# Splitting the constant loads into an early and a late group, each with its own semaphore, and adjusting the waits of the four consuming engines

A Trainium2 kernel in raw Bass for eight cores, reviewed for correctness before it was run.

## The reference

~~~python
import numpy as np
import jax
import jax.numpy as jnp
def _softmax(x, axis=-1):
    return jax.nn.softmax(x, axis=axis)
def _gelu(x):
    return jax.nn.gelu(x, approximate=True)
def _silu(x):
    return jax.nn.silu(x)
def _sigmoid(x):
    return jax.nn.sigmoid(x)
def _layernorm(x, axis=-1, eps=1e-5):
    m = jnp.mean(x, axis=axis, keepdims=True)
    v = jnp.var(x, axis=axis, keepdims=True)
    return (x - m) / jnp.sqrt(v + eps)
def _scatter_add(tgt, idx, src, axis=0):
    return tgt.at[idx].add(src)
def _segment_sum(src, seg, n):
    return jax.ops.segment_sum(src, seg, n)
kernel_name = 'mk_seq_postln_d1_jaxref_2048_a02b2d'
def setup_inputs(seed: int = 0):
    np.random.seed(seed)
    _w = jnp.asarray
    def _L0_attn_setup():
        import jax, jax.numpy as jnp
        import numpy as np
        B, S, D, H = (4, 2048, 2048, 16)
        DH = D // H
        key = jax.random.key(seed)
        ks = jax.random.split(key, 11)
        p = 0.02
        return {'x': jax.random.normal(ks[0], (B, S, D), jnp.float32), 'Wq': jax.random.normal(ks[1], (D, D), jnp.float32) * p, 'bq': jax.random.normal(ks[2], (D,), jnp.float32) * p, 'Wk': jax.random.normal(ks[3], (D, D), jnp.float32) * p, 'bk': jax.random.normal(ks[4], (D,), jnp.float32) * p, 'Wv': jax.random.normal(ks[5], (D, D), jnp.float32) * p, 'bv': jax.random.normal(ks[6], (D,), jnp.float32) * p, 'Wo': jax.random.normal(ks[7], (D, D), jnp.float32) * p, 'bo': jax.random.normal(ks[8], (D,), jnp.float32) * p, 'spiral_weight': jax.random.normal(ks[9], (H,), jnp.float32), 'helix_rotation': jax.random.normal(ks[10], (D,), jnp.float32)}
    _L0_attn_in = _L0_attn_setup()
    def _L0_ffn_setup():
        import jax, jax.numpy as jnp
        import numpy as np
        L, N, E, H, K = (2048, 8, 2048, 8192, 8)
        key = jax.random.key(seed)
        ks = jax.random.split(key, 6)
        return {'x': jax.random.normal(ks[0], (L, N, E), dtype=jnp.float32), 'proj1': jax.random.normal(ks[1], (H, E), dtype=jnp.float32) * 0.02, 'proj1_bias': jax.random.normal(ks[2], (H,), dtype=jnp.float32) * 0.02, 'proj2': jax.random.normal(ks[3], (E, H), dtype=jnp.float32) * 0.02, 'proj2_bias': jax.random.normal(ks[4], (E,), dtype=jnp.float32) * 0.02, 'gate_w': jax.random.normal(ks[5], (E, K), dtype=jnp.float32)}
    _L0_ffn_in = _L0_ffn_setup()
    _d = {
        "L0_attn_x": _L0_attn_in["x"],
        "L0_attn_Wq": _L0_attn_in["Wq"],
        "L0_attn_bq": _L0_attn_in["bq"],
        "L0_attn_Wk": _L0_attn_in["Wk"],
        "L0_attn_bk": _L0_attn_in["bk"],
        "L0_attn_Wv": _L0_attn_in["Wv"],
        "L0_attn_bv": _L0_attn_in["bv"],
        "L0_attn_Wo": _L0_attn_in["Wo"],
        "L0_attn_bo": _L0_attn_in["bo"],
        "L0_attn_spiral_weight": _L0_attn_in["spiral_weight"],
        "L0_attn_helix_rotation": _L0_attn_in["helix_rotation"],
        "L0_ffn_proj1": _L0_ffn_in["proj1"],
        "L0_ffn_proj1_bias": _L0_ffn_in["proj1_bias"],
        "L0_ffn_proj2": _L0_ffn_in["proj2"],
        "L0_ffn_proj2_bias": _L0_ffn_in["proj2_bias"],
        "L0_ffn_gate_w": _L0_ffn_in["gate_w"],
    }
    _x0 = _d["L0_attn_x"]
    _d["L0_attn_x"] = jax.random.normal(jax.random.fold_in(jax.random.key(seed), 1), (4, 2048, 2048), dtype=_x0.dtype)
    del _x0
    return _d
def reference(L0_attn_x, L0_attn_Wq, L0_attn_bq, L0_attn_Wk, L0_attn_bk, L0_attn_Wv, L0_attn_bv, L0_attn_Wo, L0_attn_bo, L0_attn_spiral_weight, L0_attn_helix_rotation, L0_ffn_proj1, L0_ffn_proj1_bias, L0_ffn_proj2, L0_ffn_proj2_bias, L0_ffn_gate_w):
    def _L0_attn_ref(x, Wq, bq, Wk, bk, Wv, bv, Wo, bo, spiral_weight, helix_rotation):
        import jax, jax.numpy as jnp
        import numpy as np
        B, S, D, H = (4, 2048, 2048, 16)
        DH = D // H
        b, s, d = x.shape
        h, dh = (H, d // H)
        q = (x @ Wq.T + bq).reshape(b, s, h, dh)
        k = (x @ Wk.T + bk).reshape(b, s, h, dh)
        v = (x @ Wv.T + bv).reshape(b, s, h, dh)
        rot = helix_rotation.reshape(h, dh)
        q = q * jnp.cos(rot)
        k = k * jnp.sin(rot)
        scores = jnp.einsum('bshd,bthd->bhst', q, k) / np.sqrt(dh).astype(np.float32)
        scores = scores * spiral_weight[None, :, None, None]
        attn = jax.nn.softmax(scores, axis=-1)
        out = jnp.einsum('bhst,bthd->bshd', attn, v).reshape(b, s, d)
        return out @ Wo.T + bo
    def _L0_ffn_ref(x, proj1, proj1_bias, proj2, proj2_bias, gate_w):
        import jax, jax.numpy as jnp
        import numpy as np
        L, N, E, H, K = (2048, 8, 2048, 8192, 8)
        dst = jnp.argmax(jnp.einsum('lne,ek->lnk', x, gate_w), axis=-1)
        h = jax.nn.gelu(jnp.einsum('lne,he->lnh', x, proj1) + proj1_bias, approximate=False)
        out = jnp.einsum('lnh,eh->lne', h, proj2) + proj2_bias
        del dst
        return out
    x = L0_attn_x
    x = _layernorm(x + _L0_attn_ref(x, L0_attn_Wq, L0_attn_bq, L0_attn_Wk, L0_attn_bk, L0_attn_Wv, L0_attn_bv, L0_attn_Wo, L0_attn_bo, L0_attn_spiral_weight, L0_attn_helix_rotation), axis=-1)
    x = _layernorm(x + _L0_ffn_ref(x, L0_ffn_proj1, L0_ffn_proj1_bias, L0_ffn_proj2, L0_ffn_proj2_bias, L0_ffn_gate_w), axis=-1)
    return x
~~~

## The kernel before

This version passed the check below.

Parts that the change does not touch are left out, as marked.

~~~python
import contextlib
import math
import numpy as np
import ml_dtypes
import concourse.bass as bass
import concourse.mybir as mybir
from concourse.bass_utils import run_bass_kernel_spmd
F32 = mybir.dt.float32
BF16 = mybir.dt.bfloat16
AF = mybir.ActivationFunctionType
ALU = mybir.AluOpType
AX = mybir.AxisListType
BF = ml_dtypes.bfloat16
PI = math.pi
RSQRT_DH = 1.0 / math.sqrt(128.0)
EPS = 1e-5
NRING = 6
G_P2 = 64
def ring(n):
    return n % NRING
def ring_full(n):
    return 16 * (n // NRING + 1)
PER_STEP = 10
# ... lines 24 to 27 left out
WO_DONE = [(1, 2, 3, 4)] * 2 + [(3, 4, 1, 2)] + [(1, 2, 3, 4)] * 5
TR_BANK = [4, 6, 0, 4, 0, 4, 0, 4]
def build():
    nc = bass.Bass("TRN2", target_bir_lowering=False)
    xtc = nc.dram_tensor("xtc", [16, 128, 2048], F32, kind="ExternalInput").ap()
    xn = nc.dram_tensor("xn", [1024, 2048], F32, kind="ExternalInput").ap()
    wqt = nc.dram_tensor("wqt", [16, 128, 2048], F32, kind="ExternalInput").ap()
    wkt = nc.dram_tensor("wkt", [16, 128, 2048], F32, kind="ExternalInput").ap()
    wvc = nc.dram_tensor("wvc", [16, 128, 2048], F32, kind="ExternalInput").ap()
    won = nc.dram_tensor("won", [16, 128, 2048], F32, kind="ExternalInput").ap()
    p1t = nc.dram_tensor("p1t", [64, 128, 2048], F32, kind="ExternalInput").ap()
    p2n = nc.dram_tensor("p2n", [4, 16, 128, 2048], F32, kind="ExternalInput").ap()
    bq2 = nc.dram_tensor("bq2", [128, 16], F32, kind="ExternalInput").ap()
    bk2 = nc.dram_tensor("bk2", [128, 16], F32, kind="ExternalInput").ap()
    bvr = nc.dram_tensor("bvr", [1, 2048], F32, kind="ExternalInput").ap()
    bor = nc.dram_tensor("bor", [1, 2048], F32, kind="ExternalInput").ap()
    b2r = nc.dram_tensor("b2r", [1, 2048], F32, kind="ExternalInput").ap()
    b1b = nc.dram_tensor("b1b", [128, 64], F32, kind="ExternalInput").ap()
    helix2 = nc.dram_tensor("helix2", [128, 16], F32, kind="ExternalInput").ap()
    spiralr = nc.dram_tensor("spiralr", [1, 16], F32, kind="ExternalInput").ap()
    ones_sq = nc.dram_tensor("ones_sq", [128, 128], BF16, kind="ExternalInput").ap()
    ident = nc.dram_tensor("ident", [128, 128], BF16, kind="ExternalInput").ap()
    onesf = nc.dram_tensor("onesf", [128, 128], F32, kind="ExternalInput").ap()
    pick8 = nc.dram_tensor("pick8", [128, 8], F32, kind="ExternalInput").ap()
    x1_scr = nc.dram_tensor("x1_scr", [1024, 2048], F32, kind="Internal").ap()
    r2_scr = nc.dram_tensor("r2_scr", [1024, 512], F32, kind="Internal").ap()
    out = nc.dram_tensor("out", [1024, 2048], F32, kind="ExternalOutput").ap()
    with contextlib.ExitStack() as ctx:
        def sbuf(name, shape, dt, **kw):
            return ctx.enter_context(nc.sbuf_tensor(name, shape, dt, **kw))
        def sem(name):
            return ctx.enter_context(nc.semaphore(name))
        H = sbuf("H", [128, 65536], BF16, is_transpose_dest=True)
        X = sbuf("X", [128, 16384], BF16)
        W = sbuf("W", [128, NRING * 2048], BF16)
        wslab = [W[:, i * 2048:(i + 1) * 2048] for i in range(NRING)]
        b2_bc = sbuf("b2_bc", [128, 2048], F32)
        bo_bc = sbuf("bo_bc", [128, 2048], F32)
        ident_sb = sbuf("ident_sb", [128, 128], BF16)
        ln_st = [sbuf(f"ln_st{i}", [128, 24], F32) for i in range(8)]
        ln_mv = [sbuf(f"ln_mv{i}", [128, 2], F32) for i in range(8)]
        ln_sd = [sbuf(f"ln_sd{i}", [128, 1], F32) for i in range(8)]
        ln_rs = [sbuf(f"ln_rs{i}", [128, 1], F32) for i in range(8)]
        ln_nm = [sbuf(f"ln_nm{i}", [128, 1], F32) for i in range(8)]
        eps_sb = sbuf("eps_sb", [128, 1], F32)
        pool_a = [H[:, 49152 + i * 1024:49152 + (i + 1) * 1024] for i in range(16)]
        kbuf = [X[:, i * 2048:(i + 1) * 2048] for i in range(2)]
        qbuf = [X[:, 4096 + i * 1024:5120 + i * 1024] for i in range(2)]
        pbuf = [X[:, 6144 + i * 1024:7168 + i * 1024] for i in range(3)]
        acc = X[:, 9216:11264].bitcast(F32)
        rec = X[:, 11264:13312].bitcast(F32)
        avraw = X[:, 13312:15360].bitcast(F32)
        sq_q = X[:, 15360:16384]
        hl = b2_bc[:, 0:1024].bitcast(BF16)
        bv_bc = [b2_bc[:, 1024 + i * 512:1536 + i * 512] for i in range(2)]
        wo_sb = ([H[:, 32768 + i * 2048:32768 + (i + 1) * 2048] for i in range(4)]
                 + [H[:, i * 2048:(i + 1) * 2048] for i in range(12)])
        xb = [H[:, 24576:28672].bitcast(F32), H[:, 28672:32768].bitcast(F32),
              W[:, 8192:12288].bitcast(F32)]
        x1bf = [H[:, 40960 + i * 2048:40960 + (i + 1) * 2048] for i in range(2)]
        hid = [H[:, i * 1024:(i + 1) * 1024] for i in range(64)]
        x1ld = [bo_bc[:, i * 512:(i + 1) * 512] for i in range(4)]
        r2a = [X[:, 8192 + i * 1024:9216 + i * 1024].bitcast(F32) for i in range(8)]
        p2_late = [H[:, 16384 + i * 2048:16384 + (i + 1) * 2048] for i in range(4)]
        r2 = [[H[:, i * 1024:(i + 1) * 1024].bitcast(F32) for i in range(8)],
              [X[:, i * 1024:(i + 1) * 1024].bitcast(F32) for i in range(8)],
              [X[:, 8192 + i * 1024:9216 + i * 1024].bitcast(F32) for i in range(8)],
              [H[:, 8192 + i * 1024:9216 + i * 1024].bitcast(F32) for i in range(8)]]
        helix_sb = sbuf("helix_sb", [128, 16], F32)
        t_a = sbuf("t_a", [128, 16], F32)
        t_b = sbuf("t_b", [128, 16], F32)
        w_sb = sbuf("w_sb", [128, 16], F32)
        cw_sb = sbuf("cw_sb", [128, 16], F32)
        sinv = sbuf("sinv", [128, 16], F32)
        cosv = sbuf("cosv", [128, 16], F32)
        qsc = sbuf("qsc", [128, 16], F32)
        bqs = sbuf("bqs", [128, 16], F32)
        bks = sbuf("bks", [128, 16], F32)
        bq2_sb = sbuf("bq2_sb", [128, 16], F32)
        bk2_sb = sbuf("bk2_sb", [128, 16], F32)
        b1_sb = sbuf("b1_sb", [128, 64], F32)
        spiral_bc = sbuf("spiral_bc", [128, 16], F32)
        ones_sq_sb = sbuf("ones_sq_sb", [128, 128], BF16)
        onesf_sb = sbuf("onesf_sb", [128, 128], F32)
        pick8_sb = sbuf("pick8_sb", [128, 8], F32)
        nmax = sbuf("nmax", [128, 2], F32)
        nsel = sbuf("nsel", [128, 8], F32)
        nbc = sbuf("nbc", [128, 2], F32)
        nprod = sbuf("nprod", [128, 1], F32)
        nroot = sbuf("nroot", [128, 1], F32)
        half_sb = sbuf("half_sb", [128, 1], F32)
        warm = sbuf("warm", [128, 1], F32)
        neg_b = sbuf("neg_b", [128, 16], F32)
        ps = ctx.enter_context(nc.psum_tensor("ps", [128, 4096], F32))
        bank = [ps[:, i * 512:(i + 1) * 512] for i in range(8)]
        pair = [ps[:, 0:1024], ps[:, 1024:2048]]
        ps_av = ps[:, 2048:3072]
        s_bias = sem("s_bias")
        s_bv = [sem("s_bv0"), sem("s_bv1")]
        s_b2 = sem("s_b2")
        s_x = [sem(f"s_x{i}") for i in range(16)]
        s_wk, s_wq = sem("s_wk"), sem("s_wq")
        s_wv = [sem(f"s_wv{i}") for i in range(4)]
        s_w = [sem(f"s_w{i}") for i in range(NRING)]
        s_wo = [sem(f"s_wo{i}") for i in range(16)]
        s_wl = [sem(f"s_wl{i}") for i in range(4)]
        s_xb = [sem(f"s_xb{i}") for i in range(3)]
        s_x1w = [sem(f"s_x1w{i}") for i in range(3)]
        s_x1r = [sem(f"s_x1r{i}") for i in range(4)]
        s_r2w = sem("s_r2w")
        s_r2r = sem("s_r2r")
        s_out = sem("s_out")
        pe_k, pe_q, pe_v = sem("pe_k"), sem("pe_q"), sem("pe_v")
        pe_nsum, pe_nall = sem("pe_nsum"), sem("pe_nall")
        pe_sc, pe_av, pe_den = sem("pe_sc"), sem("pe_av"), sem("pe_den")
        pe_wo, pe_tr = sem("pe_wo"), sem("pe_tr")
        pe_f1, pe_p2, pe_f2 = sem("pe_f1"), sem("pe_p2"), sem("pe_f2")
        a_trig, a_k, a_q = sem("a_trig"), sem("a_k"), sem("a_q")
        a_ksq, a_qsq, a_exp = sem("a_ksq"), sem("a_qsq"), sem("a_exp")
        a_av, a_den = sem("a_av"), sem("a_den")
        a_sd1, a_x1 = sem("a_sd1"), sem("a_x1")
        a_xt, a_gelu, a_sd2 = sem("a_xt"), sem("a_gelu"), sem("a_sd2")
        a_out = sem("a_out")
        d_trig, d_const, d_v = sem("d_trig"), sem("d_const"), sem("d_v")
        d_nsel, d_nprod = sem("d_nsel"), sem("d_nprod")
        d_acc, d_hl, d_norm = sem("d_acc"), sem("d_hl"), sem("d_norm")
        d_r1 = sem("d_r1")
        d_mv1, d_x1bf = sem("d_mv1"), sem("d_x1bf")
        d_r2, d_mv2, d_nm2 = sem("d_r2"), sem("d_mv2"), sem("d_nm2")
        d_out = sem("d_out")
        g_root, g_negb = sem("g_root"), sem("g_negb")
        g_bo, g_out = sem("g_bo"), sem("g_out")
        def x_t(c, i):
            return H[:, c * 8192 + i * 512:c * 8192 + (i + 1) * 512]
        def v_blk(c, b):
            o = 32768 + (c % 2) * 8192 + b * 512
            return H[:, o:o + 512]
        def half(i, n=1024):
            return slice(i * n, (i + 1) * n)
        block = ctx.enter_context(nc.Block())
        @block.sync
        def _(e):
            for dst, src in ((helix_sb, helix2), (bk2_sb, bk2), (bq2_sb, bq2),
                             (ones_sq_sb, ones_sq), (onesf_sb, onesf),
                             (pick8_sb, pick8), (b1_sb, b1b), (ident_sb, ident)):
                e.dma_start(out=dst[:], in_=src[:]).then_inc(s_bias, 16)
            e.dma_start(out=spiral_bc[:], in_=spiralr.to_broadcast([128, 16]),
                        ).then_inc(s_bias, 16)
            e.dma_start(out=bo_bc[:], in_=bor.to_broadcast([128, 2048])).then_inc(s_bias, 16)
            for c in range(4):
                if c >= 2:
                    e.wait_ge(d_v, 16 * (c - 1))
                e.dma_start(out=bv_bc[c % 2],
                            in_=bvr[:, half(c, 512)].to_broadcast([128, 512]),
                            ).then_inc(s_bv[c % 2], 16)
            e.wait_ge(pe_v, 64)
            e.wait_ge(pe_q, 32)
            for s in (2, 0, 1):
                e.dma_start(out=xb[s], in_=xn[s * 128:(s + 1) * 128, :]).then_inc(s_xb[s], 16)
            e.wait_ge(d_v, 64)
            e.wait_ge(pe_den, 16)
            e.dma_start(out=b2_bc[:], in_=b2r.to_broadcast([128, 2048])).then_inc(s_b2, 16)
            for s in range(8):
                e.wait_ge(a_x1, s + 1)
                e.dma_start(out=x1_scr[s * 128:(s + 1) * 128, :],
                            in_=xb[s % 3]).then_inc(s_x1w[s % 3], 16)
                if s + 3 < 8:
                    e.wait_ge(s_x1w[s % 3], 16 * (s // 3 + 1))
                    e.dma_start(out=xb[s % 3],
                                in_=xn[(s + 3) * 128:(s + 4) * 128, :],
                                ).then_inc(s_xb[s % 3], 16)
            e.wait_ge(s_x1w[0], 48)
            e.wait_ge(s_x1w[1], 48)
            e.wait_ge(s_x1w[2], 32)
            def x1_load(n):
                p, s = divmod(n, 8)
                e.dma_start(out=x1ld[n % 4],
                            in_=x1_scr[s * 128:(s + 1) * 128, half(p, 512)],
                            ).then_inc(s_x1r[n % 4], 16)
            for n in range(4):
                x1_load(n)
            for n in range(24):
                e.wait_ge(d_r2, n + 1)
                x1_load(n + 4)
                if n < 8:
                    e.dma_start(out=r2_scr[n * 128:(n + 1) * 128, :],
                                in_=r2a[n]).then_inc(s_r2w, 16)
            e.wait_ge(s_r2w, 128)
            e.wait_ge(pe_p2, 50)
            for s in range(8):
                e.dma_start(out=r2[0][s], in_=r2_scr[s * 128:(s + 1) * 128, :],
                            ).then_inc(s_r2r, 16)
            for s in range(8):
                rows = slice(s * 128, (s + 1) * 128)
                if s < 4:
                    e.wait_ge(d_r2, 25 + s)
                    x1_load(28 + s)
                e.wait_ge(d_out, s + 1)
                e.dma_start(out=out[rows, 1536:2048], in_=r2[3][s]).then_inc(s_out, 16)
                e.wait_ge(a_out, 2 * s + 1)
                e.dma_start(out=out[rows, 0:512], in_=r2[0][s]).then_inc(s_out, 16)
                e.wait_ge(g_out, s + 1)
                e.dma_start(out=out[rows, 1024:1536], in_=r2[2][s]).then_inc(s_out, 16)
                e.wait_ge(a_out, 2 * s + 2)
                e.dma_start(out=out[rows, 512:1024], in_=r2[1][s]).then_inc(s_out, 16)
            e.wait_ge(s_out, 512)
        @block.gpsimd
        def _(e):
            def load(dst, src, done):
                e.dma_start(out=dst, in_=src, max_dma_last_dim=8192).then_inc(done, 16)
            load(wslab[0], wkt[0], s_wk)
            for g in range(4):
                load(H[:, half(g, 2048)], xtc[g], s_x[g])
                load(wslab[2 + g], wvc[g], s_wv[g])
            load(wslab[1], wqt[0], s_wq)
            for i in range(4, 16):
                load(H[:, half(i, 2048)], xtc[i], s_x[i])
            for h in range(16):
                if h < 15:
                    e.wait_ge(pe_k, 4 * (h + 1))
                    load(wslab[0], wkt[h + 1], s_wk)
                    e.wait_ge(pe_q, 2 * (h + 1))
                    load(wslab[1], wqt[h + 1], s_wq)
                e.wait_ge(d_nprod, h + 1)
                e.tensor_tensor(nroot[:], nprod[:], half_sb[:], ALU.pow).then_inc(g_root, 1)
                e.wait_ge(g_root, h + 1)
                e.tensor_single_scalar(neg_b[:, h:h + 1], nroot[:], -1.0,
                                       ALU.mult).then_inc(g_negb, 1)
                if h % 4 == 0 and h < 12:
                    e.wait_ge(pe_v, 4 * h + 16)
                    for g in range(4):
                        load(wslab[2 + g], wvc[h + 4 + g], s_wv[g])
                if h == 12:
                    e.wait_ge(pe_av, 192)
                    for d in range(4):
                        load(wo_sb[d], won[d], s_wo[d])
            e.wait_ge(pe_v, 64)
            e.wait_ge(pe_q, 32)
            for d in range(4, 16):
                load(wo_sb[d], won[d], s_wo[d])
            def add_bo(s):
                e.wait_ge(s_xb[s % 3], 16 * (s // 3 + 1))
                e.tensor_add(xb[s % 3], xb[s % 3], bo_bc[:]).then_inc(g_bo, 1)
            def slab(n, src):
                load(wslab[ring(n)], src, s_w[ring(n)])
            e.wait_ge(s_bias, 160)
            for s in range(3):
                add_bo(s)
            e.wait_ge(pe_k, 64)
            for n in range(4):
                slab(n, p1t[n])
            for s in range(3, 8):
                add_bo(s)
            e.wait_ge(s_x1w[2], 32)
            for n in range(4, 6):
                slab(n, p1t[n])
            for n in range(6, 64):
                e.wait_ge(pe_f1, n - 5)
                slab(n, p1t[n])
            for n in range(60):
                if n < 6:
                    e.wait_ge(pe_f1, 59 + n)
                else:
                    e.wait_ge(pe_p2, n - 5)
                slab(G_P2 + n, p2n[n // 16][n % 16])
            e.wait_ge(pe_p2, 54)
            for i in range(4):
                e.dma_start(out=p2_late[i], in_=p2n[3][12 + i],
                            max_dma_last_dim=8192).then_inc(s_wl[i], 16)
            for s in range(8):
                e.wait_ge(d_nm2, s + 1)
                e.tensor_scalar(r2[2][s], r2[2][s], ln_rs[s][:], ln_nm[s][:],
                                ALU.mult, ALU.add).then_inc(g_out, 1)
        @block.tensor
        def _(t):
            def k_mm(c, i, b):
                return t.matmul(bank[b], wslab[0][:, half(i, 128)], x_t(c, i),
                                start=(i == 0), stop=(i == 15))
            def q_mm(c, i, b):
                return t.matmul(bank[b], wslab[1][:, half(i, 128)], x_t(c, i),
                                start=(i == 0), stop=(i == 15))
            def v_mm(blk, i, b):
                return t.matmul(bank[b], x_t(blk // 4, i)[:, half(blk % 4, 128)],
                                wslab[2 + i // 4][:, half(i % 4, 512)],
                                start=(i == 0), stop=(i == 15))
            def norm_sums(h, dst):
                t.wait_ge(a_ksq, 2 * (h + 1))
                t.wait_ge(a_qsq, h + 1)
                for c in range(4):
                    t.matmul(dst[32 * c:32 * c + 32, 0:512], ones_sq_sb[:, 0:32],
                             hl[:, half(c, 512)], start=True, stop=True)
                for c in range(2):
                    ins = t.matmul(dst[64 * c:64 * c + 64, 512:1024],
                                   ones_sq_sb[:, 0:64], sq_q[:, half(c, 512)],
                                   start=True, stop=True)
                ins.then_inc(pe_nsum, 1)
            def norm_all(h, dst):
                t.wait_ge(d_nsel, h + 1)
                t.matmul(dst[:, 0:8], onesf_sb[:], nsel[:], start=True,
                         stop=True).then_inc(pe_nall, 1)
            for g in range(4):
                t.wait_ge(s_x[g], 16)
                if g == 0:
                    t.wait_ge(s_wk, 16)
                for i in range(4 * g, 4 * g + 4):
                    ins = k_mm(0, i, 0)
                if g == 3:
                    ins.then_inc(pe_k, 1)
                t.wait_ge(s_wv[g], 16)
                for b in range(4):
                    for i in range(4 * g, 4 * g + 4):
                        ins = v_mm(b, i, 2 + b)
                    if g == 3:
                        ins.then_inc(pe_v, 1)
            t.wait_ge(s_wq, 16)
            for i in range(16):
                ins = q_mm(0, i, 1)
            ins.then_inc(pe_q, 1)
            for g in range(4):
                t.wait_ge(s_x[4 + g], 16)
                for i in range(4 * g, 4 * g + 4):
                    ins = k_mm(1, i, 6)
                if g == 3:
                    ins.then_inc(pe_k, 1)
                for i in range(4 * g, 4 * g + 4):
                    ins = q_mm(1, i, 7)
                if g == 3:
                    ins.then_inc(pe_q, 1)
                for b, to in ((4, 0), (5, 2), (6, 3), (7, 1)):
                    if g == 0:
                        if to == 0:
                            t.wait_ge(a_k, 1)
                        elif to == 1:
                            t.wait_ge(a_q, 1)
                        else:
                            t.wait_ge(d_v, to - 1)
                    for i in range(4 * g, 4 * g + 4):
                        ins = v_mm(b, i, to)
                    if g == 3:
                        ins.then_inc(pe_v, 1)
            for c in (2, 3):
                if c == 2:
                    t.wait_ge(d_v, 3)
                else:
                    t.wait_ge(d_v, 11)
                for i in range(16):
                    if i % 4 == 0:
                        t.wait_ge(s_x[4 * c + i // 4], 16)
                    ins = k_mm(c, i, 2 + c)
                ins.then_inc(pe_k, 1)
                for b in range(4 * c, 4 * c + 4):
                    if b == 8:
                        t.wait_ge(d_v, 4)
                    elif b == 9:
                        t.wait_ge(a_k, 3)
                    elif b == 13:
                        t.wait_ge(a_k, 4)
                    elif b == 12:
                        t.wait_ge(d_v, 12)
                    else:
                        t.wait_ge(d_v, b - 1)
                    for i in range(16):
                        ins = v_mm(b, i, 4 + (b + c + 1) % 2)
                    ins.then_inc(pe_v, 1)
                    if b == 13:
                        t.wait_ge(d_v, 7)
                        norm_sums(0, pair[1])
                    if b == 14:
                        norm_all(0, pair[1])
            def filler(h, u):
                j, i = divmod(u, 16)
                b = 6 + j % 2
                if i == 0:
                    if j < 2:
                        if h == 0:
                            t.wait_ge((a_k, a_q)[j], 2)
                        elif h <= 12:
                            t.wait_ge(d_v, 4 * h + 15 + j)
                        else:
                            t.wait_ge(a_q, 2 * h + 1 + j)
                    elif j < 6:
                        t.wait_ge(a_k, 4 * (h + 1) + j - 1)
                    elif j < 8:
                        t.wait_ge(a_q, 2 * (h + 1) + j - 5)
                    else:
                        t.wait_ge(d_v, 16 + 4 * h + j - 7)
                if u == 0:
                    t.wait_ge(s_wk, 16 * (h + 2))
                if u == 64:
                    t.wait_ge(s_wq, 16 * (h + 2))
                if j == 6 and h % 4 == 0 and i % 4 == 0:
                    t.wait_ge(s_wv[i // 4], 16 * (h // 4 + 2))
                if j < 4:
                    ins = k_mm(j, i, b)
                elif j < 6:
                    ins = q_mm(j - 4, i, b)
                else:
                    ins = v_mm(4 * (h % 4) + j - 6, i, b)
                if i == 15:
                    ins.then_inc(pe_k if j < 4 else pe_q if j < 6 else pe_v, 1)
            def fill(h, u0, u1):
                for u in range(u0, min(u1, 16 * jobs(h))):
                    filler(h, u)
            def p_v(n):
                h, tc = divmod(n, 16)
                t.wait_ge(a_exp, n + 1)
                if tc == 0:
                    if h % 4 == 0:
                        t.wait_ge(d_v, 4 * h + 16)
                    if h > 0:
                        t.wait_ge(a_av, h)
                for sc in range(2):
                    ins = t.matmul(bank[4 + sc], v_blk(h // 4, tc)[:, half(h % 4, 128)],
                                   pbuf[n % 3][:, half(sc, 512)],
                                   start=(tc == 0), stop=(tc == 15))
                ins.then_inc(pe_av, 1)
            def denom(h, dst):
                t.wait_ge(d_hl, h + 1)
                for sc in range(2):
                    for part in range(2):
                        ins = t.matmul(dst[:, half(sc, 512)], ones_sq_sb[:],
                                       hl[:, half(2 * part + sc, 512)],
                                       start=(part == 0), stop=(part == 1))
                ins.then_inc(pe_den, 1)
            for h in range(16):
                t.wait_ge(a_k, 4 * (h + 1))
                t.wait_ge(a_q, 2 * (h + 1))
                for tc in range(16):
                    n = 16 * h + tc
                    k = turn(h, tc)
                    if n == 0:
                        t.wait_ge(d_v, 8)
                    elif n == 1:
                        t.wait_ge(d_nprod, 1)
# ... lines 462 to 490 left out
            def transposes(s, b0):
                t.wait_ge(d_x1bf, s + 1)
                for k in range(2):
                    dst = bank[b0 + k].bitcast(BF16)
                    for i in range(8):
                        c = (k * 8 + i) * 128
                        ins = t.transpose(dst[:, i * 128:(i + 1) * 128],
                                          x1bf[s % 2][:, c:c + 128], ident_sb[:])
                    ins.then_inc(pe_tr, 1)
            def wo_mm(s, d, c):
# ... lines 501 to 603 left out
        def _(a):
# ... lines 605 to 646 left out
            k_out(0, 2)
            k_out(0, 3)
            k_square(0, 1)
            for h in range(16):
                for tc in range(16):
                    n = 16 * h + tc
                    if tc == 0:
                        a.wait_ge(g_negb, h + 1)
                    if n >= 3:
                        a.wait_ge(pe_av, n - 2)
                        a.wait_ge(d_acc, n - 2)
                    a.wait_ge(pe_sc, n + 1)
                    a.activation(out=pbuf[n % 3], in_=pair[turn(h, tc) % 2], func=AF.Exp,
                                 bias=neg_b[:, h:h + 1]).then_inc(a_exp, 1)
                    if tc == 0 and h > 0:
                        p_v_out(h - 1)
                    if tc == 2 and h > 0:
                        denom_out(h - 1, pair[(turn(h, 2) + 1) % 2])
                    if h < 15:
                        for j in range(6):
                            if tc == (16 * j + 15) // PER_STEP:
                                if j < 4:
                                    k_out(h + 1, j)
                                else:
                                    q_out(h + 1, j - 4)
                        if tc == 7:
                            k_square(h + 1, 0)
                        if tc == 8:
                            k_square(h + 1, 1)
                        if tc == 10:
                            q_square(h + 1)
            p_v_out(15)
            denom_out(15, pair[(turn(15, 15) + 1) % 2])
            def xt_copy(s):
                for k in range(2):
                    a.wait_ge(pe_tr, 2 * s + k + 1)
                    a.activation(
                        out=X[:, k * 8192:(k + 1) * 8192].rearrange(
                            "p (i c) -> p i c", c=1024)[:, :, half(s, 128)],
                        in_=bank[TR_BANK[s] + k].bitcast(BF16).rearrange(
                            "p (i c) -> p i c", c=128),
                        func=AF.Copy).then_inc(a_xt, 1)
            for s in range(8):
                if s > 2:
                    xt_copy(s - 1)
                a.wait_ge(d_mv1, s + 1)
                a.activation(out=ln_sd[s][:], in_=ln_mv[s][:, 1:2], func=AF.Sqrt,
                             bias=eps_sb[:]).then_inc(a_sd1, 1)
                a.wait_ge(d_x1bf, s + 1)
                if s == 7:
                    xt_copy(7)
                a.activation(out=xb[s % 3], in_=xb[s % 3], func=AF.Identity,
                             scale=ln_rs[s][:], bias=ln_nm[s][:]).then_inc(a_x1, 1)
                if s == 1:
                    xt_copy(0)
                    xt_copy(1)
            for ho in range(64):
                a.wait_ge(pe_f1, ho + 1)
                if ho == 24:
                    a.wait_ge(s_x1w[0], 48)
                    a.wait_ge(s_x1w[1], 48)
                a.activation(out=hid[ho], in_=ps[:, half(ho % 4)], func=AF.Gelu,
                             bias=b1_sb[:, ho:ho + 1]).then_inc(a_gelu, 1)
            for s in range(8):
                a.wait_ge(d_mv2, s + 1)
                a.activation(out=ln_sd[s][:], in_=ln_mv[s][:, 1:2], func=AF.Sqrt,
                             bias=eps_sb[:]).then_inc(a_sd2, 1)
                a.wait_ge(d_nm2, s + 1)
                for c in range(2):
                    a.activation(out=r2[c][s], in_=r2[c][s], func=AF.Identity,
                                 scale=ln_rs[s][:], bias=ln_nm[s][:]).then_inc(a_out, 1)
        @block.vector
        def _(v):
            v.memset(eps_sb[:], EPS)
            v.memset(half_sb[:], 0.5)
            v.wait_ge(s_bias, 160)
            v.tensor_single_scalar(t_a[:], helix_sb[:], PI, ALU.is_gt)
            v.drain()
            v.scalar_tensor_tensor(t_b[:], t_a[:], -2 * PI, helix_sb[:],
                                   ALU.mult, ALU.add)
            v.drain()
            v.tensor_single_scalar(t_a[:], t_b[:], -PI, ALU.is_lt)
            v.drain()
            v.scalar_tensor_tensor(w_sb[:], t_a[:], 2 * PI, t_b[:], ALU.mult, ALU.add)
            v.drain()
            v.tensor_single_scalar(t_b[:], w_sb[:], PI / 2, ALU.add)
            v.drain()
            v.tensor_single_scalar(t_a[:], t_b[:], PI, ALU.is_gt)
            v.drain()
            v.scalar_tensor_tensor(cw_sb[:], t_a[:], -2 * PI, t_b[:],
                                   ALU.mult, ALU.add).then_inc(d_trig, 1)
            v.wait_ge(a_trig, 1)
            v.scalar_tensor_tensor(qsc[:], cosv[:], RSQRT_DH, spiral_bc[:],
                                   ALU.mult, ALU.mult)
            v.drain()
            v.tensor_mul(bqs[:], bq2_sb[:], qsc[:])
            v.drain()
            v.tensor_mul(bks[:], bk2_sb[:], sinv[:]).then_inc(d_const, 1)
            def v_out(m, b):
                c = m // 16
                v.wait_ge(pe_v, m + 1)
                if m % 16 == 0:
                    v.wait_ge(s_bv[c % 2], 16 * (c // 2 + 1))
                    if c >= 2:
                        v.wait_ge(pe_av, 64 * (c - 1))
                v.tensor_add(v_blk(c, m % 16), bank[b], bv_bc[c % 2]).then_inc(d_v, 1)
            def norm_pick(h, src):
                v.wait_ge(pe_nsum, h + 1)
                v.tensor_reduce(nmax[:], src.rearrange("p (n f) -> p n f", n=2), AX.X,
                                ALU.max)
                v.drain()
                v.tensor_scalar(nsel[:, 0:4], pick8_sb[:, 0:4], nmax[:, 0:1], None, ALU.mult)
                v.tensor_scalar(nsel[:, 4:8], pick8_sb[:, 4:8], nmax[:, 1:2], None,
                                ALU.mult).then_inc(d_nsel, 1)
            def norm_out(h, src):
                v.wait_ge(pe_nall, h + 1)
                v.tensor_reduce(nbc[:], src[:, 0:8].rearrange("p (n f) -> p n f", n=2),
                                AX.X, ALU.max)
                v.drain()
                if h > 0:
                    v.wait_ge(g_root, h)
                v.tensor_scalar(nprod[:], nbc[:, 0:1], nbc[:, 1:2], 1e-30, ALU.mult,
                                ALU.add).then_inc(d_nprod, 1)
            def recip(h, i):
                v.wait_ge(a_den, h + 1)
                v.reciprocal(rec[:, half(i, 256)], rec[:, half(i, 256)])
            def normalise(h):
                v.wait_ge(a_av, h + 1)
                v.drain()
                v.tensor_mul(pool_a[h], avraw, rec).then_inc(d_norm, 1)
            for m in range(14):
                v_out(m, ((2, 3, 4, 5), (0, 2, 3, 1), (5, 4, 5, 4), (4, 5))[m // 4][m % 4])
# ... lines 779 to 868 left out
def stage_inputs(L0_attn_x, L0_attn_Wq, L0_attn_bq, L0_attn_Wk, L0_attn_bk,
# ... lines 870 to 875 left out
    def slabs(W, oc, ec):
        A = np.asarray(W, f).T
# ... lines 878 to 880 left out
    def chunks(A):
        return np.ascontiguousarray(
            A.reshape(4, 4, 128, 4, 512).transpose(3, 0, 2, 1, 4)
        ).reshape(16, 128, 2048)
    pick8 = np.zeros((128, 8), f)
    for n in range(4):
        pick8[32 * n, n] = 1
        pick8[64 * (n % 2), 4 + n] = 1
    shared = {
        "wqt": slabs(L0_attn_Wq, 16, 16),
# ... lines 891 to 899 left out
        "bvr": np.asarray(L0_attn_bv, f).reshape(1, 2048),
        "bor": np.asarray(L0_attn_bo, f).reshape(1, 2048),
        "b2r": np.asarray(L0_ffn_proj2_bias, f).reshape(1, 2048),
        "b1b": np.ascontiguousarray(
            np.asarray(L0_ffn_proj1_bias, f).reshape(64, 128).T),
        "helix2": np.ascontiguousarray(
            np.asarray(L0_attn_helix_rotation, f).reshape(16, 128).T),
        "spiralr": np.asarray(L0_attn_spiral_weight, f).reshape(1, 16),
        "ones_sq": np.ones((128, 128), BF),
        "ident": np.eye(128, dtype=BF),
        "onesf": np.ones((128, 128), f),
        "pick8": pick8,
    }
    x = np.asarray(L0_attn_x, f)
# ... lines 914 to 934 left out
~~~

## The change

The start of the kernel should wait only for the constants that the trig, norm and query/key scaling code needs. Seven small loads stay on `s_bias`. The FFN bias `b1_sb`, the transpose identity `ident_sb` and the large broadcast `bo_bc` move to a new semaphore `s_late`, with `bo_bc` held back until the first sixteen V blocks are out. Each engine then waits for the part of each group that it uses.

~~~diff
--- before.py
+++ after.py
@@ -121,9 +121,9 @@
         ps = ctx.enter_context(nc.psum_tensor("ps", [128, 4096], F32))
         bank = [ps[:, i * 512:(i + 1) * 512] for i in range(8)]
         pair = [ps[:, 0:1024], ps[:, 1024:2048]]
         ps_av = ps[:, 2048:3072]
-        s_bias = sem("s_bias")
+        s_bias, s_late = sem("s_bias"), sem("s_late")
         s_bv = [sem("s_bv0"), sem("s_bv1")]
         s_b2 = sem("s_b2")
         s_x = [sem(f"s_x{i}") for i in range(16)]
         s_wk, s_wq = sem("s_wk"), sem("s_wq")
@@ -168,16 +168,21 @@
         @block.sync
         def _(e):
             for dst, src in ((helix_sb, helix2), (bk2_sb, bk2), (bq2_sb, bq2),
                              (ones_sq_sb, ones_sq), (onesf_sb, onesf),
-                             (pick8_sb, pick8), (b1_sb, b1b), (ident_sb, ident)):
+                             (pick8_sb, pick8)):
                 e.dma_start(out=dst[:], in_=src[:]).then_inc(s_bias, 16)
             e.dma_start(out=spiral_bc[:], in_=spiralr.to_broadcast([128, 16]),
                         ).then_inc(s_bias, 16)
-            e.dma_start(out=bo_bc[:], in_=bor.to_broadcast([128, 2048])).then_inc(s_bias, 16)
             for c in range(4):
-                if c >= 2:
-                    e.wait_ge(d_v, 16 * (c - 1))
+                if c == 2:
+                    e.dma_start(out=b1_sb[:], in_=b1b[:]).then_inc(s_late, 16)
+                    e.dma_start(out=ident_sb[:], in_=ident[:]).then_inc(s_late, 16)
+                    e.wait_ge(d_v, 16)
+                    e.dma_start(out=bo_bc[:], in_=bor.to_broadcast([128, 2048]),
+                                ).then_inc(s_late, 16)
+                if c == 3:
+                    e.wait_ge(d_v, 32)
                 e.dma_start(out=bv_bc[c % 2],
                             in_=bvr[:, half(c, 512)].to_broadcast([128, 512]),
                             ).then_inc(s_bv[c % 2], 16)
             e.wait_ge(pe_v, 64)
@@ -269,9 +274,9 @@
                 e.wait_ge(s_xb[s % 3], 16 * (s // 3 + 1))
                 e.tensor_add(xb[s % 3], xb[s % 3], bo_bc[:]).then_inc(g_bo, 1)
             def slab(n, src):
                 load(wslab[ring(n)], src, s_w[ring(n)])
-            e.wait_ge(s_bias, 160)
+            e.wait_ge(s_late, 48)
             for s in range(3):
                 add_bo(s)
             e.wait_ge(pe_k, 64)
             for n in range(4):
@@ -324,8 +329,9 @@
             def norm_all(h, dst):
                 t.wait_ge(d_nsel, h + 1)
                 t.matmul(dst[:, 0:8], onesf_sb[:], nsel[:], start=True,
                          stop=True).then_inc(pe_nall, 1)
+            t.wait_ge(s_bias, 112)
             for g in range(4):
                 t.wait_ge(s_x[g], 16)
                 if g == 0:
                     t.wait_ge(s_wk, 16)
@@ -393,8 +399,9 @@
                         t.wait_ge(d_v, 7)
                         norm_sums(0, pair[1])
                     if b == 14:
                         norm_all(0, pair[1])
+            t.wait_ge(s_late, 32)
             def filler(h, u):
                 j, i = divmod(u, 16)
                 b = 6 + j % 2
                 if i == 0:
@@ -699,8 +706,9 @@
                              scale=ln_rs[s][:], bias=ln_nm[s][:]).then_inc(a_x1, 1)
                 if s == 1:
                     xt_copy(0)
                     xt_copy(1)
+            a.wait_ge(s_late, 32)
             for ho in range(64):
                 a.wait_ge(pe_f1, ho + 1)
                 if ho == 24:
                     a.wait_ge(s_x1w[0], 48)
@@ -718,9 +726,9 @@
         @block.vector
         def _(v):
             v.memset(eps_sb[:], EPS)
             v.memset(half_sb[:], 0.5)
-            v.wait_ge(s_bias, 160)
+            v.wait_ge(s_bias, 112)
             v.tensor_single_scalar(t_a[:], helix_sb[:], PI, ALU.is_gt)
             v.drain()
             v.scalar_tensor_tensor(t_b[:], t_a[:], -2 * PI, helix_sb[:],
                                    ALU.mult, ALU.add)
~~~

## The check

The check is the build for the chip, then a run in the instruction-level simulator with its race detector on. The run must end, and the outputs must be finite and agree with the reference within bounds. The ways it can end:

A. it passes
B. a data race: two accesses to the same memory (SBUF, PSUM or DRAM) that nothing orders, a PSUM bank conflict among them
C. a semaphore race: a wait that different increments can meet, or an increment or clear that is not ordered with a wait and can change what the wait sees
D. deadlock or hang: instructions wait on each other for ever, whether the build finds the cycle, the simulator stops, or the run times out
E. NaN or inf turns up in an output or on the way
F. wrong values: finite, but they differ from the reference by more than the check allows
G. a read of memory that was never written or still holds another tile's data, or an access out of bounds
H. the build refuses the kernel: no space, an operand or instruction that the hardware rules do not allow, or a check of the builder such as low-precision accumulation
I. the chip stops the program with an error

## The review, before the run

**Counts.** `s_bias` now receives six loads from the tuple loop plus `spiral_bc`, which is 7 × 16 = 112. The vector and tensor engines both wait for 112, the full total. `s_late` receives `b1_sb`, `ident_sb` and `bo_bc`, which is 48. GpSimd waits for 48; the tensor and scalar engines wait for 32. No visible wait on `s_bias` at 160 remains. A leftover in the omitted lines would hang, but ACT's early work is gated by `d_trig` and `d_const`, so it has no need of one.

**Deadlock.** `b1_sb` and `ident_sb` are issued at `c == 2` before `e.wait_ge(d_v, 16)`, so the tensor wait for 32 does not depend on later tensor work. `bo_bc` needs `d_v` 16, which needs the first sixteen V blocks. All of those are issued before `t.wait_ge(s_late, 32)`. The `bv_bc` waits keep their values, 16 for `c == 2` and 32 for `c == 3`. No cycle is visible.

**Early constants.** `helix_sb`, `bk2_sb`, `bq2_sb`, `pick8_sb` and `spiral_bc` are read by the vector engine after its full wait. `ones_sq_sb` and `onesf_sb` are read by the tensor engine after its new full wait. These are safe.

**`bo_bc`.** Its reader is `add_bo` on GpSimd, after `e.wait_ge(s_late, 48)`, the full count. Its reuse as `x1ld` comes after all eight `a_x1`, as before. This is safe.

**`b1_sb` in the Gelu loop.** The scalar engine waits for 32 after the eight layer-norm steps. Those steps follow `d_mv1`, which should follow `g_bo`, which follows the GpSimd wait for 48. All three loads have landed by then, so this wait is not in doubt.

**`t.wait_ge(s_late, 32)` on the tensor engine.** This place deserves the least trust. It is meant to say that `b1_sb` and `ident_sb` have landed, but three DMAs increment `s_late`, and 32 is not the total.

The third DMA, `bo_bc`, is issued after `e.wait_ge(d_v, 16)`. That wait proves sixteen V blocks were evacuated. It says nothing about the completion of the two earlier DMAs: neither the vector nor the sync engine waits on `s_late` on that path. The tensor engine has raised `pe_v` to 16 before it reaches its `s_late` wait. The vector engine can therefore raise `d_v` to 16, and sync can issue `bo_bc`, while the tensor wait is still pending.

The value 32 can then come from `b1_sb` + `ident_sb`, from `b1_sb` + `bo_bc`, from `ident_sb` + `bo_bc`, or from part counts of all three. Issue order on one queue does not help. The Trainium skill's page "DMA: Bandwidth & Descriptors" states that completion is not FIFO per issuing engine, and that a threshold on a semaphore shared by DMAs in flight can be filled by a later one.

The rest of the kernel avoids this shape. Loads that are waited for one by one use a semaphore per slot (`s_x`, `s_w`, `s_xb`, `s_x1r`), and the visible groups on one semaphore (`s_bias`, `s_r2w`, `s_out`) are waited for in total.

**Does the ambiguity corrupt data?** Probably not. The tensor engine's only use of this group is `ident_sb` in `transposes`, after `d_x1bf`. That should follow `g_bo` and so the wait for 48. In simulated time the two small loads also finish long before `bo_bc` starts. Values should be right, so the complaint would concern the semaphore rather than memory. The run can pass only if the detector treats same-queue DMA completions as ordered.

**Numerics, layout, space.** Operands, shapes and arithmetic are unchanged. One extra semaphore is added, and the total is below the 256 on the core, of which some are reserved.

Chances: A 22%, B 4%, C 68%, D 3%, E 0.5%, F 0.5%, G 1%, H 0.5%, I 0.5%.

Forecast: C.

## The result

The version failed with a semaphore race.

~~~text
SemaphoreRace: SP (I-58) increments semaphore 101:s_late from 32 to 48 and is not ordered after PE (I-1108)'s wait for it >= 32, which can be met by SP (I-55) (incremented it to 16), SP (I-56) (incremented it to 32) and also by SP (I-56) (incremented it to 32) and this update: on hardware the wait may pass after either.
~~~

## The repair

A later version passed the same check. Against the failing version:

~~~diff
--- before.py
+++ after.py
@@ -117,18 +117,19 @@
         nroot = sbuf("nroot", [128, 1], F32)
         half_sb = sbuf("half_sb", [128, 1], F32)
         warm = sbuf("warm", [128, 1], F32)
         neg_b = sbuf("neg_b", [128, 16], F32)
         ps = ctx.enter_context(nc.psum_tensor("ps", [128, 4096], F32))
         bank = [ps[:, i * 512:(i + 1) * 512] for i in range(8)]
         pair = [ps[:, 0:1024], ps[:, 1024:2048]]
         ps_av = ps[:, 2048:3072]
         s_bias, s_late = sem("s_bias"), sem("s_late")
+        s_bo = sem("s_bo")
         s_bv = [sem("s_bv0"), sem("s_bv1")]
         s_b2 = sem("s_b2")
         s_x = [sem(f"s_x{i}") for i in range(16)]
         s_wk, s_wq = sem("s_wk"), sem("s_wq")
         s_wv = [sem(f"s_wv{i}") for i in range(4)]
         s_w = [sem(f"s_w{i}") for i in range(NRING)]
         s_wo = [sem(f"s_wo{i}") for i in range(16)]
         s_wl = [sem(f"s_wl{i}") for i in range(4)]
         s_xb = [sem(f"s_xb{i}") for i in range(3)]
@@ -173,19 +174,19 @@
                 e.dma_start(out=dst[:], in_=src[:]).then_inc(s_bias, 16)
             e.dma_start(out=spiral_bc[:], in_=spiralr.to_broadcast([128, 16]),
                         ).then_inc(s_bias, 16)
             for c in range(4):
                 if c == 2:
                     e.dma_start(out=b1_sb[:], in_=b1b[:]).then_inc(s_late, 16)
                     e.dma_start(out=ident_sb[:], in_=ident[:]).then_inc(s_late, 16)
                     e.wait_ge(d_v, 16)
                     e.dma_start(out=bo_bc[:], in_=bor.to_broadcast([128, 2048]),
-                                ).then_inc(s_late, 16)
+                                ).then_inc(s_bo, 16)
                 if c == 3:
                     e.wait_ge(d_v, 32)
                 e.dma_start(out=bv_bc[c % 2],
                             in_=bvr[:, half(c, 512)].to_broadcast([128, 512]),
                             ).then_inc(s_bv[c % 2], 16)
             e.wait_ge(pe_v, 64)
             e.wait_ge(pe_q, 32)
             for s in (2, 0, 1):
                 e.dma_start(out=xb[s], in_=xn[s * 128:(s + 1) * 128, :]).then_inc(s_xb[s], 16)
@@ -269,19 +270,19 @@
             e.wait_ge(pe_v, 64)
             e.wait_ge(pe_q, 32)
             for d in range(4, 16):
                 load(wo_sb[d], won[d], s_wo[d])
             def add_bo(s):
                 e.wait_ge(s_xb[s % 3], 16 * (s // 3 + 1))
                 e.tensor_add(xb[s % 3], xb[s % 3], bo_bc[:]).then_inc(g_bo, 1)
             def slab(n, src):
                 load(wslab[ring(n)], src, s_w[ring(n)])
-            e.wait_ge(s_late, 48)
+            e.wait_ge(s_bo, 16)
             for s in range(3):
                 add_bo(s)
             e.wait_ge(pe_k, 64)
             for n in range(4):
                 slab(n, p1t[n])
             for s in range(3, 8):
                 add_bo(s)
             e.wait_ge(s_x1w[2], 32)
             for n in range(4, 6):
~~~

## Which parts matter

Each of these was run through the same check:

- only the part of the repair at lines 126 to 126 (from `s_bv = [sem("s_bv0"), sem("s_bv1")]`) of the failing version: failed with a semaphore race, as before
- the repair without its part at lines 182 to 182 (from `).then_inc(s_late, 16)`) of the failing version: failed with a semaphore race, as before
- the repair without its part at lines 278 to 278 (from `e.wait_ge(s_late, 48)`) of the failing version: deadlocked ("DeadlockException: Deadlock detected! / simulate(): machine quiescent with 5 timeline(s) still parked — deadlock: /   core 0 I-11785: parked on SemWait { wait: SyncWait { sync_type: semaphore, id: 203, ant_name: Some("d_mv1"), wait_mode: sem_ge_imm, wait_value: Some(1), wait_reg: None }, receive_overhead_ns: 4 }")

## Why

**The fault.** Three DMAs increment `s_late`: `b1_sb`, `ident_sb` and `bo_bc`. Their total is 48. The tensor engine asks for less than the total:

`t.wait_ge(s_late, 32)`

The semaphore is new in this change, so the diff holds every use of it. This is the tensor engine's only wait on it, and so it is the message's PE (I-1108). The three increments in code order are `b1_sb` to 16, `ident_sb` to 32 and `bo_bc` to 48. By those values, SP (I-55), (I-56) and (I-58) are these three loads.

A wait for 32 means "the first two have landed" only if the third cannot be counted until those two have landed or the wait has passed. Nothing ensures either. The order of events is as follows.

1. Sync issues `b1_sb` and `ident_sb`, then waits at `e.wait_ge(d_v, 16)`.
2. The tensor engine raises `pe_v` for V blocks 0 to 15 before it reaches its `s_late` wait. The vector engine answers each block with one `d_v`.
3. Sync passes at `d_v` 16 and issues `bo_bc`. Neither the tensor wait nor the landing of the two small loads is a condition for this.

So `bo_bc`'s increment is unordered against the tensor wait. The message gives the two sets that can make 32: (I-55) with (I-56), or (I-56) with "this update". In the second set, `b1_sb` has not been counted. The simulated run itself counted 16, 32, 48 in code order; the complaint is about what the program allows.

**What removes it.** The repair sends `bo_bc` to its own semaphore with `.then_inc(s_bo, 16)`. `s_late` now totals 32, and both remaining waits on it ask for that total. No later increment can stand in for an earlier one. `s_bo` has one load and one wait for 16. This cures the ambiguity and does not merely hide it.

The partial runs separate the lines:

- The declaration `s_bo = sem("s_bo")` alone fails with the same race, so it only makes the name available.
- Without the change at the `bo_bc` load, the race remains. GpSimd would also have nothing to raise `s_bo` in that variant, but the race is what was reported. The move of the increment is therefore the curing line.
- Without the change to GpSimd's wait, the run deadlocks. In GpSimd's code, `e.wait_ge(s_late, 48)` comes before `add_bo` and its `g_bo` increments, while `s_late` can now reach only 32. GpSimd is the first waiter, and no holder is left to raise the semaphore. The parked wait for `d_mv1` at 1 matches `a.wait_ge(d_mv1, s + 1)` at `s = 0`, the only such wait in the printed code. It comes later and, going by this run, depends on GpSimd getting past its wait; the vector lines between them are left out. This line keeps the count consistent; it does not cure the race.

**What has nothing to do with it.** The two waits for 112 on `s_bias` (seven loads) and the `c == 2` and `c == 3` waits on `d_v` are unchanged in the passing version. The tensor and scalar waits for 32 are unchanged too, but they do bear on the fault: 32 is now the full total of `s_late`.

**Not settled.** The message names only the tensor wait. Whether the scalar engine's wait for 32 would have been reported in the failing version is not shown. Raising the tensor wait to 48 might also remove this report, since the tensor work that `bo_bc` needs is issued before that wait: not run.

## On a chip

The Trainium skill's page "DMA: Bandwidth & Descriptors" says that completion is not FIFO per issuing engine and that a later DMA's completions can fill a shared count, so on a chip this wait could pass before `b1_sb` or `ident_sb` has landed. Wrong data is unlikely in this kernel: the visible readers come after `d_x1bf` and `d_mv1`, and the deadlocked partial run supports that `d_mv1` needs GpSimd to get past its full-count wait. The vector code that links them is left out above and no chip run is shown.

## The review in hindsight

The review chose C and named the line and the mechanism that the tool reported. The deciding step was to compare the wait's value with the semaphore's total ("three DMAs increment `s_late`, and 32 is not the total"). It then asked whether `e.wait_ge(d_v, 16)` orders the third load after the first two or after the tensor wait.

It followed `d_v` back to `pe_v` and placed that work before the tensor engine's wait in program order. That showed that `bo_bc` can be issued while the wait is still pending.

It also kept two questions apart: whether the semaphore is ambiguous, and whether data would be corrupted. It answered the second "Probably not" and still forecast the semaphore fault, which is how the check ended.

Its list of ways to reach 32 is longer than the tool's, which names one alternative set, `ident_sb` with `bo_bc`. That is not an error. The chain from `d_x1bf` and `d_mv1` back to `g_bo` was marked as "should follow", which is fair, because those vector lines are left out. No real flaw shows.

## What to carry to other kernels

When several DMAs share one semaphore, add up all its increments and compare every wait with that total. A wait for less does not show which loads have landed unless each later increment is ordered after that wait or after the landing of the loads it is meant to cover; issue order on one queue does not provide this. When loads are split into groups, give each group that is waited for separately its own semaphore, and change every wait that used the old total, or the race turns into a deadlock.
